# A change to a kernel

A Trainium2 kernel in raw Bass. Each change is traced through the code before it is run; then its result is given, and at the end why.

## The inputs

The reference program's inputs, by name, type and shape:

~~~text
x: float32 [8, 100, 512]
ctx_1024: float32 [8, 722, 512]
L0_xattn_Wq: float32 [512, 512]
L0_xattn_bq: float32 [512]
L0_xattn_Wk: float32 [512, 512]
L0_xattn_bk: float32 [512]
L0_xattn_Wv: float32 [512, 512]
L0_xattn_bv: float32 [512]
L0_xattn_Wo: float32 [512, 512]
L0_xattn_bo: float32 [512]
L0_ffn_theta: float32 [512, 512]
L0_ffn_phi: float32 [512, 512]
L0_ffn_theta_noise: float32 [512, 512]
L0_ffn_phi_noise: float32 [512, 512]
~~~

## The kernel

This version passes the check below. Parts that the changes do not touch are left out, as marked.

~~~python
from contextlib import ExitStack
import concourse.bass as bass
from concourse import mybir
F32 = mybir.dt.float32
BF16 = mybir.dt.bfloat16
F16 = mybir.dt.float16
I32 = mybir.dt.int32
ALU = mybir.AluOpType
ACT = mybir.ActivationFunctionType
AX = mybir.AxisListType.X
P = 128
TWO_PI = 6.283185307179586
TWO_PI_HI = 6.28125
TWO_PI_LO = TWO_PI - TWO_PI_HI
ROUND = 1.5 * 2.0 ** 23
PI_BELOW = 3.1415925
W_SCALE = 64.0
LN_EPS = 1e-5
SUM_TOL = 1e-5
TOP = 48
PIECES = 12
NEWTON_MAX = 28
LOWEST = -3.0e38
class Ring:
    def __init__(self, per_pass):
        self.n, self.per_pass, self.passes = 0, per_pass, 0
    def take(self):
        n = self.n
        self.n += 1
        return n % 2, n, n + self.passes * self.per_pass if self.per_pass else n
def build_kernel(nc, x, ctx_in, Wq, bq, Wk, bk, Wv, bv, Wo, bo, theta, phi, theta_noise, phi_noise, out):
    B, L, D = x.shape
    N = ctx_in.shape[3]
    H = 16
    DH = D // H
    DC = D // P
    G = H // DC
    NC = -(-N // P)
    LAST = N - (NC - 1) * P
    HALF = N // 2
    TH = NC // 2 * L
    SCALE = float(DH) ** -0.5
    NCAND = 8 * PIECES
    cuts = [N * i // PIECES for i in range(PIECES + 1)]
    USES = H + 1 + NC // 2 + 2 + 1 + 1 + DC
    assert D == DC * P and H == DC * G and N == 2 * HALF and NC % 2 == 0 and USES % 2 == 0
    es = ExitStack()
    with es:
        def sb(name, shape, dt=F32):
            return es.enter_context(nc.sbuf_tensor(name, shape, dt))
        def sem(name):
            return es.enter_context(nc.semaphore(name))
# ... lines 53 to 60 left out
        S = sb("S", [P, H, NC * P])
# ... lines 62 to 69 left out
        bo_b = sb("bo_b", [L, D])
        xq, xr, xn, x1, x2n, att = (sb(n, [L, D]) for n in ("xq", "xr", "xn", "x1", "x2n", "att"))
        sq = sb("sq", [L, 2, D])
        cand = sb("cand", [L, G, NCAND])
        top = sb("top", [L, G, TOP])
        topz, csum, gk = (sb(n, [L, G, TOP]) for n in ("topz", "csum", "gk"))
        chain0, inv_k = sb("chain0", [L, G, TOP]), sb("inv_k", [L, G, TOP])
        g_max = sb("g_max", [L, G])
        neg_tau = sb("neg_tau", [L, H])
        row_sum = sb("row_sum", [L, H])
        flag = sb("flag", [L, 2 * G])
        bit, flag_bits = sb("bit", [1, 2 * G]), sb("flag_bits", [1, 2 * G])
        flag_code, flag_i = sb("flag_code", [1, 1]), sb("flag_i", [1, 1], I32)
        again = sb("again", [P, 32])
        againT = sb("againT", [P, 32])
        again_m = sb("again_m", [P, 1])
        again_i = sb("again_i", [P, 1], I32)
        count, inv_count, new_sum, delta = (sb(n, [L, 1]) for n in ("count", "inv_count", "new_sum", "delta"))
        eps_t = sb("eps_t", [L, 1])
        eps_c = eps_t[:, :]
        scratch = cand[:, :, :].rearrange("p g n -> p (g n)").bitcast(BF16)[:, 0:N]
        st1, mv1, sd1 = sb("st1", [L, 6]), sb("mv1", [L, 2]), sb("sd1", [L, 2])
        st2, mv2, sd2 = sb("st2", [L, 6]), sb("mv2", [L, 2]), sb("sd2", [L, 2])
        work = es.enter_context(nc.psum_tensor("work", [P, 2, 2, 512], F32))
        tps = es.enter_context(nc.psum_tensor("tps", [P, 2, 512], F32))
        mix_bank = es.enter_context(nc.psum_tensor("mix_bank", [P, 512], F32))
        flag_bank = es.enter_context(nc.psum_tensor("flag_bank", [P, 512], F32))
        mix_ps, flag_ps = mix_bank[:, 0:L], flag_bank[0:1, 0:2 * G]
# ... lines 98 to 102 left out
        dve_const, angle_step = sem("dve_const"), sem("angle_step")
# ... lines 104 to 110 left out
        s_ready, tau_ready, relu_done = sem("s_ready"), sem("tau_ready"), sem("relu_done")
        flag_ready, flag_sum, verified = sem("flag_ready"), sem("flag_sum"), sem("verified")
        pT_full, pT_ready, mix_full, mix_read = (sem(n) for n in ("pT_full", "pT_ready", "mix_full", "mix_read"))
        att_ready, x1_ready, res_ready = (sem(n) for n in ("att_ready", "x1_ready", "res_ready"))
        find, tau_step, check_step, fix = sem("find"), sem("tau_step"), sem("check_step"), sem("fix")
        scores_seen = sem("scores_seen")
        ln1_stat, ln1_sd, ln1_step, xn_ready = (sem(n) for n in ("ln1_stat", "ln1_sd", "ln1_step", "xn_ready"))
        ln2_stat, ln2_sd, ln2_step, x2n_ready = (sem(n) for n in ("ln2_stat", "ln2_sd", "ln2_step", "x2n_ready"))
        x2T_ready, sq_ready, sqsum_ready, root_ready, y_ready = (
            sem(n) for n in ("x2T_ready", "sq_ready", "sqsum_ready", "root_ready", "y_ready"))
        block = es.enter_context(nc.Block())
        def passes(eng, one_pass, ring=None):
            one_pass(0, True, False)
            if ring:
                ring.passes = 0
                start = ring.n
            with eng.Fori(1, B - 1) as b:
                if ring:
                    ring.passes = b - 1
                one_pass(b, False, False)
            if ring:
                ring.passes = 0
                assert ring.n - start == ring.per_pass
                ring.n = start + (B - 2) * ring.per_pass
            one_pass(B - 1, False, True)
        @block.sync
        def _(sp):
            def load_ctx(b):
                sp.wait_ge(ctx_lo_ready, NC // 2 * b)
                sp.dma_start(ctxT_f[:, :, :],
                             ctx_in[bass.ds(b, 1), :, :, :].rearrange("a p c n -> p (a c) n")).then_inc(in_ctx, 16)
            def load_x(buf, b, done):
                sp.dma_start(buf[:, :], x[bass.ds(b, 1), :, :].rearrange("a l d -> l (a d)")).then_inc(done, 16)
            def weight(dst, src, done):
                sp.dma_start(dst, src.rearrange("(c p) n -> p c n", p=P)).then_inc(done, 16)
            load_x(xq, 0, in_xq)
            sp.dma_start(ctxT_f[:, :, :],
                         ctx_in[0:1, :, :, :].rearrange("a p c n -> p (a c) n")).then_inc(in_ctx, 16)
            for dst, src in ((bq_c, bq), (bk_c, bk), (bv_c, bv)):
                sp.dma_start(dst[:, :], src.rearrange("(m p) -> p m", p=P),
                             allow_slow_non_contiguous=True).then_inc(in_bias, 16)
            sp.dma_start(bo_b[:, :], bo.rearrange("(a n) -> a n", a=1).broadcast_to([L, D])).then_inc(in_bias, 16)
            weight(wq[:, :, :], Wq, in_wq)
            weight(S[:, 0:DC, 0:D], Wk, in_wk)
            weight(S[:, DC:2 * DC, 0:D], Wv, in_wv)
            weight(wcos[:, :, :], theta, in_angle)
            weight(v[:, 0:DC, :], theta_noise, in_angle)
            weight(wsin[:, :, :], phi, in_angle)
            weight(wo[:, :, :], Wo, in_wo)
            sp.wait_ge(xn_ready, 1)
            load_x(xq, 1, in_xq)
            sp.wait_ge(angle_step, 1)
            weight(v[:, 0:DC, :], phi_noise, in_angle)
            def one_pass(b, first, last):
                if not last:
                    if not first:
                        sp.wait_ge(xn_ready, b + 1)
                        load_x(xq, b + 1, in_xq)
                    load_ctx(b + 1)
                if first:
                    load_x(xr, 0, in_xr)
                else:
                    sp.wait_ge(x1_ready, b)
                    load_x(xr, b, in_xr)
                if not first:
                    store(b - 1)
                    sp.wait_ge(stored, 16 * b)
                    sp.sem_inc(store_seen, 1)
            def store(b):
                sp.wait_ge(y_ready, b + 1)
                sp.dma_start(out[bass.ds(b, 1), :, :].rearrange("a l d -> l (a d)"), att[:, :]).then_inc(stored, 16)
            passes(sp, one_pass)
            store(B - 1)
            sp.wait_ge(stored, 16 * B)
# ... lines 185 to 236 left out
            def residual(b):
                pool.wait_ge(in_xr, 16 * (b + 1))
                pool.tensor_tensor(xr[:, :], xr[:, :], bo_b[:, :], ALU.add).then_inc(res_ready, 1)
                pool.wait_ge(res_ready, b + 1)
            prepare(0)
            def one_pass(b, first, last):
                if not last:
                    prepare(b + 1)
                residual(b)
            passes(pool, one_pass)
        @block.tensor
        def _(pe):
            ring = Ring(USES)
            def take():
                return work[:, ring.take()[0], :, :]
            def transpose_x(src, psum):
                for c in range(DC):
                    last = nc.tensor.transpose(psum[:, c * L:(c + 1) * L], src[:, c * P:(c + 1) * P], ident[0:L, 0:L])
                return last
# ... lines 256 to 260 left out
            def project(psum, lhs, w):
                for c in range(DC):
                    last = nc.tensor.matmul(psum, lhs(c), w(c), start=(c == 0), stop=(c == DC - 1))
                return last
            def q_of(b, half, sem_before, value):
                pe.wait_ge(xT_ready, b + 1)
                pe.wait_ge(sem_before, value)
                buf = take()
                for m in (2 * half, 2 * half + 1):
                    last = project(buf[:, 0, m * L:(m + 1) * L],
                                   lambda c: wq[:, c, m * P:(m + 1) * P], lambda c: xT[:, c, :])
                last.then_inc(work_full, 1)
            def k_of(b, m, sem_before, value):
                if m == 0:
                    pe.wait_ge(ctx_lo_ready, NC // 2 * (b + 1))
                pe.wait_ge(sem_before, value)
                buf = take()
                for half in range(2):
                    last = project2(buf[:, half, 0:HALF], lambda c, i: wk2[:, i, c, m * P:(m + 1) * P],
                                    lambda c, j: ctxT2[:, j, c, half * HALF:(half + 1) * HALF])
                last.then_inc(work_full, 1)
            def v_of(b, i, last_pass):
                if i == 0:
                    pe.wait_ge(s_ready, H * (b + 1))
                elif i == 1 and last_pass:
                    pe.wait_ge(att_ready, b)
                elif i == 1:
                    pe.wait_ge(xT_ready, b + 2)
                else:
                    pe.wait_ge(v_ready, NC // 2 * b + i - 1)
                buf = take()
                for j in range(2):
                    kc = 2 * i + j
                    last = project2(buf[:, j, :], lambda c, i: ctxT2[:, i, c, kc * P:(kc + 1) * P],
                                    lambda c, j: wv2[:, j, c, :])
                last.then_inc(work_full, 1)
            def scores(b, h):
                if h % G == 0:
                    pe.wait_ge(k_lo_ready, DC * b + h // G + 1)
                if h < 2:
                    pe.wait_ge(k_f_ready, DC * (b + 1) - 1 + h)
                else:
                    pe.wait_ge(s_ready, H * b + h - 1)
                buf = take()
                for half in range(2):
                    for n, (i, j) in enumerate(((0, 0), (0, 1), (1, 0))):
                        last = nc.tensor.matmul(buf[0:L, half, 0:HALF], qz2[:, i, h // G, h % G, :],
                                                kT2[:, j, h // G, half * HALF:(half + 1) * HALF],
                                                start=(n == 0), stop=(n == 2))
                last.then_inc(work_full, 1)
            def transpose_p(b, g, j):
                if j == 0:
                    pe.wait_ge(verified, 2 * b + g // 2 + 1)
                h = G * g + j
                for half in range(2):
                    if j > 0:
                        pe.wait_ge(pT_ready, 2 * (H * b + h) + half - 1)
                    for c in range(NC // 2):
                        kc = half * NC // 2 + c
                        last = nc.tensor.transpose(tps[:, half, c * L:(c + 1) * L],
                                                   S[0:L, h, kc * P:(kc + 1) * P], ident[0:L, 0:L])
                    last.then_inc(pT_full, 1)
            def mix(b, g):
                pe.wait_ge(pT_ready, 2 * (H * b + G * (g + 1)))
                if g == 0:
                    pe.wait_ge(v_ready, NC // 2 * (b + 1))
                else:
                    pe.wait_ge(mix_read, DC * b + g)
                for kc in range(NC):
                    for j in range(G):
                        h = G * g + j
                        last = nc.tensor.matmul(mix_ps[DH * j:DH * (j + 1), :], v[:, kc, DH * h:DH * (h + 1)],
                                                pT[:, j, kc * L:(kc + 1) * L],
                                                start=(kc == 0), stop=(kc == NC - 1))
                last.then_inc(mix_full, 1)
            def sum_flags(b, part):
                pe.wait_ge(flag_ready, 2 * b + part + 1)
                nc.tensor.matmul(flag_ps, ones[0:L, :], flag[:, :], start=True, stop=True).then_inc(flag_sum, 1)
            def o_part(b, c, buf):
                pe.wait_ge(mix_read, DC * b + c + 1)
                return nc.tensor.matmul(buf[0:L, 0, :], aT[:, c, :], wo[:, c, :], start=(c == 0), stop=(c == DC - 1))
            def o_of(b, buf):
                return [o_part(b, c, buf) for c in range(DC)][-1]
            def xT_of(b, buf):
                pe.wait_ge(xn_ready, b + 1)
                return transpose_x(xn, buf[:, 1, :])
            def x2T_of(b, sem_before, value):
                pe.wait_ge(sem_before, value)
                pe.wait_ge(x2n_ready, b + 1)
                transpose_x(x2n, take()[:, 0, :]).then_inc(work_full, 1)
# ... lines 351 to 367 left out
            def one_pass(b, first, last):
                pe.wait_ge(qz_ready, 2 * G * (b + 1))
                for g in range(DC):
                    for j in range(G):
                        if not first:
                            transpose_p(b - 1, g, j)
                        scores(b, G * g + j)
                        if g == 0 and j == 0 and not first:
                            sum_flags(b - 1, 1)
                    if not first:
                        mix(b - 1, g)
                pe.wait_ge(s_ready, H * (b + 1) - 1)
                buf = take()
                if first:
                    pe.wait_ge(in_wo, 16)
                else:
                    end = o_of(b - 1, buf)
                if not last:
                    end = xT_of(b + 1, buf)
                end.then_inc(work_full, 1)
                for i in range(NC // 2):
                    v_of(b, i, last)
                if not last:
                    q_of(b + 1, 0, v_ready, NC // 2 * b + 2)
                    q_of(b + 1, 1, v_ready, NC // 2 * b + 3)
                if first:
                    k_of(b + 1, 0, q_raw_ready, 2 * (b + 1) + 1)
                    k_of(b + 1, 1, q_raw_ready, 2 * (b + 1) + 2)
                    k_of(b + 1, 2, k_f_ready, DC * (b + 1) + 1)
                    k_of(b + 1, 3, k_f_ready, DC * (b + 1) + 2)
                    sum_flags(b, 0)
                else:
                    if last:
                        x2T_of(b - 1, v_ready, NC // 2 * b + 2)
                    else:
                        x2T_of(b - 1, q_raw_ready, 2 * (b + 1) + 1)
                        k_of(b + 1, 0, q_raw_ready, 2 * (b + 1) + 2)
                    pe.wait_ge(ffn_w, 2)
                    ffn_of(b - 1, v_ready, NC // 2 * (b + 1))
                    sum_flags(b, 0)
                    if not last:
                        k_of(b + 1, 1, k_f_ready, DC * (b + 1) + 1)
                        k_of(b + 1, 2, sq_ready, b)
                        k_of(b + 1, 3, k_f_ready, DC * (b + 1) + 2)
# ... lines 412 to 427 left out
        def _(act):
            ring = Ring(USES)
            def empty():
                slot, n, count_now = ring.take()
                act.wait_ge(work_full, count_now + 1)
                return work[:, slot, :, :]
            def at_start(b):
                return isinstance(b, int) and b == 0
            def copy(dst, src, **kw):
                return nc.scalar.activation(dst, src, ACT.Copy, **kw)
            def q_of(b, half):
                ms = slice(2 * half, 2 * half + 2)
                copy(q_raw[:, ms, :], empty()[:, 0, 2 * half * L:2 * (half + 1) * L].rearrange("p (m l) -> p m l", m=2),
                     scale=SCALE).then_inc(q_raw_ready, 1)
            def ctxT_of(b, i):
                if i == 0:
                    act.wait_ge(in_ctx, 16 * (b + 1))
                at = slice(2 * i * P, min(2 * (i + 1) * P, N))
                copy(ctxT2[:, 0, :, at], ctxT_f[:, :, at]).then_inc(ctx_hi_ready, 1)
            def k_of(b, m):
                src = empty()
                for part, dst in enumerate((kT2[:, 0, m, :], k_f[:, m % 2, :])):
                    if part == 1 and (m > 1 or not at_start(b)):
                        act.wait_ge(k_lo_ready, DC * b + m - 1)
                    last = nc.scalar.activation(dst.rearrange("p (a n) -> p a n", a=2), src[:, :, 0:HALF],
                                                ACT.Identity, bias=bk_c[:, m:m + 1], scale=1.0 / W_SCALE)
                last.then_inc(k_f_ready, 1)
            def v_of(b, i):
                copy(v[:, 2 * i:2 * i + 2, :], empty()[:, :, :], scale=1.0 / W_SCALE).then_inc(v_ready, 1)
            def s_of(b, h):
                copy(S[0:L, h, 0:N].rearrange("p (a n) -> p a n", a=2),
                     empty()[0:L, :, 0:HALF]).then_inc(s_ready, 1)
            def relu(b, h):
                if h % G == 0:
                    act.wait_ge(tau_ready, DC * b + h // G + 1)
                nc.scalar.activation(S[0:L, h, 0:N], S[0:L, h, 0:N], ACT.Relu, bias=neg_tau[:, h:h + 1],
                                     accum_out=row_sum[:, h:h + 1]).then_inc(relu_done, 1)
            def pT_of(b, g, j):
                if g > 0:
                    act.wait_ge(mix_full, DC * b + g)
                for half in range(2):
                    act.wait_ge(pT_full, 2 * (H * b + G * g + j) + half + 1)
                    copy(pT[:, j, half * TH:(half + 1) * TH], tps[:, half, 0:TH]).then_inc(pT_ready, 1)
            def mix_of(b, g):
                act.wait_ge(mix_full, DC * b + g + 1)
                nc.scalar.activation(aT[:, g, :], mix_ps, ACT.Identity, bias=bv_c[:, g:g + 1]).then_inc(mix_read, 1)
            def ln_sd(b, mv, sd, stat, done):
                act.wait_ge(stat, b + 1)
                nc.scalar.activation(sd[:, 0:1], mv[:, 1:2], ACT.Sqrt, bias=eps_c).then_inc(done, 1)
            def squares(b):
                nc.scalar.activation(sq[:, :, :], empty()[0:L, :, :], ACT.Square).then_inc(sq_ready, 1)
            def root(b):
                act.wait_ge(sqsum_ready, b + 1)
                nc.scalar.activation(sq[:, 0, :], sq[:, 1, :], ACT.Sqrt).then_inc(root_ready, 1)
            def x2T_of(b):
                copy(x2T[:, :, :], empty()[:, 0, 0:DC * L].rearrange("p (m l) -> p m l", m=DC))\
                    .then_inc(x2T_ready, 1)
            def sines(i, buf):
                act.wait_ge(angle_ready, i + 1)
                nc.scalar.activation(buf[:, :, :], buf[:, :, :], ACT.Sin).then_inc(ffn_w, 1)
# ... lines 488 to 495 left out
            ln_sd(1, mv1, sd1, ln1_stat, ln1_sd)
            act.wait_ge(in_bias, 64)
            for m in range(DC):
                k_of(0, m)
            def one_pass(b, first, last):
                if first:
                    act.wait_ge(split_ready, 2)
                for g in range(DC):
                    for j in range(G):
                        if not first:
                            pT_of(b - 1, g, j)
                        s_of(b, G * g + j)
                        if g == 0 and j == 0 and not first and not last:
                            ln_sd(b + 1, mv1, sd1, ln1_stat, ln1_sd)
                        if g == DC - 1 and not first:
                            relu(b, j)
                    if not first:
                        mix_of(b - 1, g)
                src = empty()
                if not first:
                    if last:
                        act.wait_ge(stored, 16 * (b - 1))
                    copy(att[:, :], src[0:L, 0, :]).then_inc(att_ready, 1)
                if not last:
                    copy(xT[:, :, :], src[:, 1, 0:DC * L].rearrange("p (m l) -> p m l", m=DC)).then_inc(xT_ready, 1)
                if first:
                    act.wait_ge(angle_step, 9)
                for i in range(NC // 2):
                    if not first:
                        relu(b, G + i)
                    v_of(b, i)
                    if not last:
                        ctxT_of(b + 1, i)
                    if first:
                        relu(b, i)
                    if i == 1 and first:
                        sines(0, wcos)
                        sines(1, wsin)
                if first:
                    relu(b, G - 1)
                    q_of(b + 1, 0)
                    q_of(b + 1, 1)
                    for m in range(DC):
                        k_of(b + 1, m)
                        relu(b, G + m)
                    for h in range(2 * G, H):
                        relu(b, h)
                else:
                    ln_sd(b - 1, mv2, sd2, ln2_stat, ln2_sd)
                    relu(b, 2 * G - 1)
                    if not last:
                        q_of(b + 1, 0)
                        q_of(b + 1, 1)
                    relu(b, 2 * G)
                    x2T_of(b - 1)
                    relu(b, 2 * G + 1)
                    if not last:
                        k_of(b + 1, 0)
                    relu(b, 2 * G + 2)
                    relu(b, 2 * G + 3)
                    squares(b - 1)
                    root(b - 1)
                    for m in range(1, DC):
                        relu(b, 3 * G + m - 1)
                        if m == DC - 1:
                            relu(b, 3 * G + m)
                        if not last:
                            k_of(b + 1, m)
            passes(act, one_pass, ring)
            b = B - 1
            for g in range(DC):
                for j in range(G):
                    pT_of(b, g, j)
                mix_of(b, g)
            act.wait_ge(stored, 16 * (B - 1))
            copy(att[:, :], empty()[0:L, 0, :]).then_inc(att_ready, 1)
            ln_sd(b, mv2, sd2, ln2_stat, ln2_sd)
            x2T_of(b)
            squares(b)
            root(b)
        @block.vector
        def _(dve):
            FIND = G + G * (2 * TOP // 8 - 1)
            def layer_norm(b, src, in_wait, stats, mv, sd, dst, stat, sd_done, step, done):
                dve.sem_clear(step)
                in_wait()
                nc.vector.bn_stats(stats[:, :], src[:, :]).then_inc(step, 1)
                dve.wait_ge(step, 1)
                nc.vector.bn_aggr(mv[:, :], stats[:, :]).then_inc(stat, 1)
                dve.wait_ge(sd_done, b + 1)
                nc.vector.reciprocal(sd[:, 1:2], sd[:, 0:1]).then_inc(step, 1)
                dve.wait_ge(step, 2)
                nc.vector.tensor_scalar(dst[:, :], src[:, :], mv[:, 0:1], sd[:, 1:2],
                                        ALU.subtract, ALU.mult).then_inc(done, 1)
            def ln1(b):
                layer_norm(b, xq, lambda: dve.wait_ge(in_xq, 16 * (b + 1)), st1, mv1, sd1, xn,
                           ln1_stat, ln1_sd, ln1_step, xn_ready)
            def thresholds(b, g):
                base = step = 0
                dve.wait_ge(s_ready, H * b + G * (g + 1))
                dve.sem_inc(scores_seen, 1)
                dve.sem_clear(find)
                dve.sem_clear(tau_step)
                for j in range(G):
                    h = G * g + j
                    for i in range(PIECES):
                        last = nc.vector.max(cand[:, j, 8 * i:8 * i + 8], S[0:L, h, cuts[i]:cuts[i + 1]])
                    last.then_inc(find, 1)
                n = G
                for r in range(TOP // 8):
                    for j in range(G):
                        dve.wait_ge(find, base + n - G + j + 1)
                        nc.vector.max(top[:, j, 8 * r:8 * r + 8], cand[:, j, :]).then_inc(find, 1)
                    n += G
                    if r < TOP // 8 - 1:
                        for j in range(G):
                            dve.wait_ge(find, base + n - G + j + 1)
                            nc.vector.match_replace(cand[:, j, :], top[:, j, 8 * r:8 * r + 8], cand[:, j, :],
                                                    LOWEST).then_inc(find, 1)
                        n += G
                assert n == FIND
                dve.wait_ge(find, base + FIND)
                nc.vector.tensor_tensor(topz[:, :, :], top[:, :, :], top[:, :, 0:1].broadcast_to([L, G, TOP]),
                                        ALU.subtract).then_inc(tau_step, 1)
                dve.wait_ge(tau_step, step + 1)
                flat = lambda t: t[:, :, :].rearrange("p g k -> p (g k)")
                nc.vector.tensor_tensor_scan(flat(csum), flat(chain0), flat(topz), 0.0,
                                             ALU.mult, ALU.add).then_inc(tau_step, 1)
                dve.wait_ge(tau_step, step + 2)
                nc.vector.scalar_tensor_tensor(flat(gk), flat(csum), -1.0, flat(inv_k),
                                               ALU.add, ALU.mult).then_inc(tau_step, 1)
                dve.wait_ge(tau_step, step + 3)
                nc.vector.reduce_max(g_max[:, :], gk[:, :, :], AX).then_inc(tau_step, 1)
                dve.wait_ge(tau_step, step + 4)
                nc.vector.scalar_tensor_tensor(neg_tau[:, G * g:G * (g + 1)], g_max[:, :], -1.0, top[:, :, 0],
                                               ALU.mult, ALU.subtract).then_inc(tau_ready, 1)
            def newton(h, n, total):
                p = S[0:L, h, 0:N]
                nc.vector.tensor_scalar(scratch[:, :], p, 0.0, None, ALU.is_gt, ALU.add,
                                        accum_out=count[:, :]).then_inc(fix, 1)
                dve.wait_ge(fix, n + 1)
                nc.vector.reciprocal(inv_count[:, :], count[:, :]).then_inc(fix, 1)
                dve.wait_ge(fix, n + 2)
                nc.vector.scalar_tensor_tensor(delta[:, :], total, -1.0, inv_count[:, :],
                                               ALU.add, ALU.mult).then_inc(fix, 1)
                dve.wait_ge(fix, n + 3)
                nc.vector.tensor_scalar(delta[:, :], delta[:, :], 0.0, None, ALU.max).then_inc(fix, 1)
                dve.wait_ge(fix, n + 4)
                nc.vector.scalar_tensor_tensor(p, p, delta[:, :], chain0[:, 0, 0:1].broadcast_to([L, N]),
                                               ALU.subtract, ALU.max, accum_out=new_sum[:, :]).then_inc(fix, 1)
                dve.wait_ge(fix, n + 5)
                return n + 5
            def refine(h):
                dve.sem_clear(fix)
                n = newton(h, 0, row_sum[:, h:h + 1])
                n = newton(h, n, new_sum[:, :])
                nc.vector.tensor_scalar(again[0:L, 0:1], new_sum[:, :], 1.0 + SUM_TOL, None, ALU.is_gt).then_inc(fix, 1)
                dve.wait_ge(fix, n + 1)
                nc.vector.transpose(againT[:, :], again[:, :]).then_inc(fix, 1)
                dve.wait_ge(fix, n + 2)
                nc.vector.reduce_max(again_m[:, :], againT[:, :], AX).then_inc(fix, 1)
                dve.wait_ge(fix, n + 3)
                nc.vector.tensor_copy(again_i[:, :], again_m[:, :]).then_inc(fix, 1)
                dve.wait_ge(fix, n + 4)
                left = [dve.value_load(again_i[32 * q:32 * q + 1, 0:1], min_val=0, max_val=1) for q in range(P // 32)]
                with dve.If(left[0] + left[1] + left[2] + left[3] > 0):
                    with dve.Fori(0, NEWTON_MAX) as _:
                        dve.sem_clear(fix)
                        newton(h, 0, new_sum[:, :])
            def mark(b, part):
                dve.wait_ge(relu_done, H * b + 2 * G * (part + 1))
                nc.vector.tensor_scalar(flag[:, :], row_sum[:, 2 * G * part:2 * G * (part + 1)], 1.0 + SUM_TOL, None,
                                        ALU.is_gt).then_inc(flag_ready, 1)
            def settle(b, part):
                dve.sem_clear(check_step)
                dve.wait_ge(flag_sum, 2 * b + part + 1)
                nc.vector.tensor_scalar(flag_bits[:, :], flag_ps, 0.5, None, ALU.is_gt).then_inc(check_step, 1)
                dve.wait_ge(check_step, 1)
                nc.vector.scalar_tensor_tensor(flag_bits[:, :], flag_bits[:, :], 1.0, bit[:, :], ALU.mult, ALU.mult,
                                               accum_out=flag_code[:, :]).then_inc(check_step, 1)
                dve.wait_ge(check_step, 2)
                nc.vector.tensor_copy(flag_i[:, :], flag_code[:, :]).then_inc(check_step, 1)
                dve.wait_ge(check_step, 3)
                todo = dve.value_load(flag_i[0:1, 0:1], min_val=0, max_val=2 ** (2 * G) - 1)
                with dve.If(todo > 0):
                    for n in range(2 * G):
                        with dve.If((todo >> n) & 1 > 0):
                            refine(2 * G * part + n)
                dve.sem_inc(verified, 1)
            def tail1(b):
                def x1_of():
                    dve.wait_ge(att_ready, b + 1)
                    dve.wait_ge(res_ready, b + 1)
                    nc.vector.tensor_tensor(x1[:, :], att[:, :], xr[:, :], ALU.add).then_inc(x1_ready, 1)
                    dve.wait_ge(x1_ready, b + 1)
                layer_norm(b, x1, x1_of, st2, mv2, sd2, x2n, ln2_stat, ln2_sd, ln2_step, x2n_ready)
            def sum_squares(b):
                dve.wait_ge(sq_ready, b + 1)
                nc.vector.tensor_tensor(sq[:, 1, :], sq[:, 0, :], sq[:, 1, :], ALU.add).then_inc(sqsum_ready, 1)
            def tail2(b):
                dve.wait_ge(root_ready, b + 1)
                nc.vector.tensor_tensor(att[:, :], x1[:, :], sq[:, 0, :], ALU.add).then_inc(y_ready, 1)
            def angles(i, w, shift):
                n = [4 * i]
                turns = pT[:, :, :].rearrange("p g n -> p (g n)")[:, 0:DC * D].rearrange("p (c n) -> p c n", c=DC)
                def link(ins):
                    ins.then_inc(angle_step, 1)
                    n[0] += 1
                    dve.wait_ge(angle_step, n[0])
                n[0] = 8 * i
                link(nc.vector.tensor_tensor(w[:, :, :], w[:, :, :], v[:, 0:DC, :], ALU.add))
                link(nc.vector.tensor_scalar(turns, w[:, :, :], shift, 1.0 / TWO_PI, ALU.add, ALU.mult))
                link(nc.vector.tensor_scalar(turns, turns, ROUND, None, ALU.add))
                link(nc.vector.tensor_scalar(turns, turns, ROUND, None, ALU.subtract))
                link(nc.vector.scalar_tensor_tensor(w[:, :, :], turns, -TWO_PI_HI, w[:, :, :], ALU.mult, ALU.add))
                link(nc.vector.scalar_tensor_tensor(w[:, :, :], turns, -TWO_PI_LO, w[:, :, :], ALU.mult, ALU.add))
                link(nc.vector.tensor_scalar(w[:, :, :], w[:, :, :], shift, PI_BELOW, ALU.add, ALU.min))
                link(nc.vector.tensor_scalar(w[:, :, :], w[:, :, :], -PI_BELOW, None, ALU.max))
                dve.sem_inc(angle_ready, 1)
            nc.vector.memset(chain0[:, :, 1:TOP], 1.0)
            nc.vector.memset(chain0[:, :, 0:1], 0.0)
            nc.vector.memset(again[:, :], 0.0)
            for n in range(2 * G):
                nc.vector.memset(bit[:, n:n + 1], float(2 ** n))
            for k in range(TOP):
                last = nc.vector.memset(inv_k[:, :, k:k + 1], 1.0 / (k + 1))
            last.then_inc(dve_const, 1)
            nc.vector.memset(eps_c, LN_EPS).then_inc(dve_const, 2)
            dve.wait_ge(dve_const, 3)
            ln1(0)
            for n, (w2, heads, loaded) in enumerate(((wk2, slice(0, DC), in_wk), (wv2, slice(DC, 2 * DC), in_wv))):
                dve.wait_ge(loaded, 16)
                nc.vector.tensor_scalar(w2[:, 0, :, :], S[:, heads, 0:D], W_SCALE, None,
                                        ALU.mult).then_inc(weight_step, 1)
                dve.wait_ge(weight_step, n + 1)
                nc.vector.scalar_tensor_tensor(w2[:, 1, :, :], S[:, heads, 0:D], W_SCALE, w2[:, 0, :, :],
                                               ALU.mult, ALU.subtract).then_inc(split_ready, 1)
            ln1(1)
            dve.wait_ge(in_angle, 48)
            angles(0, wcos, TWO_PI / 4)
            dve.wait_ge(in_angle, 64)
            angles(1, wsin, 0.0)
            def one_pass(b, first, last):
                if not first:
                    mark(b - 1, 1)
                if not first and not last:
                    ln1(b + 1)
                if not first:
                    settle(b - 1, 1)
                thresholds(b, 0)
                thresholds(b, 1)
                thresholds(b, 2)
                if not first:
                    tail1(b - 1)
                mark(b, 0)
                thresholds(b, 3)
                if not first:
                    sum_squares(b - 1)
                settle(b, 0)
                if not first:
                    tail2(b - 1)
# ... lines 757 to 762 left out
_INS = ["x", "ctx_1024", "L0_xattn_Wq", "L0_xattn_bq", "L0_xattn_Wk", "L0_xattn_bk", "L0_xattn_Wv", "L0_xattn_bv",
        "L0_xattn_Wo", "L0_xattn_bo", "L0_ffn_theta", "L0_ffn_phi", "L0_ffn_theta_noise", "L0_ffn_phi_noise"]
def kernel(**inputs):
# ... lines 766 to 770 left out
    for name in _INS:
# ... lines 772 to 776 left out
        args.append(nc.dram_tensor(f"in_{name}", a.shape, mybir.dt.from_np(a.dtype), kind="ExternalInput").ap())
    args.append(nc.dram_tensor("out_y", inputs["x"].shape, F32, kind="ExternalOutput").ap())
# ... lines 779 to 782 left out
~~~

## The check

Each version is built for the chip and then run in the instruction-level simulator with its race detector on. The run must end, and the outputs must be finite and agree with the reference within bounds. A version can fail by a data race, a semaphore race, a deadlock, NaN or inf, wrong values, a read of memory that it has not written, or a refusal by the build. The simulator fills memory that was never written with NaN and refuses most reads of bytes that still belong to an earlier tile.

## Change 1, to the kernel above

~~~diff
--- before.py
+++ after.py
@@ -17,10 +17,9 @@
 W_SCALE = 64.0
 LN_EPS = 1e-5
 SUM_TOL = 1e-5
-TOP = 48
 PIECES = 12
+RANKS = (3, 5, 8, 8)
 NEWTON_MAX = 28
-LOWEST = -3.0e38
 class Ring:
     def __init__(self, per_pass):
         self.n, self.per_pass, self.passes = 0, per_pass, 0
@@ -70,16 +69,14 @@
         bo_b = sb("bo_b", [L, D])
         xq, xr, xn, x1, x2n, att = (sb(n, [L, D]) for n in ("xq", "xr", "xn", "x1", "x2n", "att"))
         sq = sb("sq", [L, 2, D])
-        cand = sb("cand", [L, G, NCAND])
-        top = sb("top", [L, G, TOP])
-        topz, csum, gk = (sb(n, [L, G, TOP]) for n in ("topz", "csum", "gk"))
-        chain0, inv_k = sb("chain0", [L, G, TOP]), sb("inv_k", [L, G, TOP])
-        g_max = sb("g_max", [L, G])
+        cand = sb("cand", [L, 2 * G, NCAND])
+        dif, over = sb("dif", [L, 2 * G, NCAND]), sb("over", [L, 2 * G, NCAND], BF16)
+        tau_t, f_sum, count_g = (sb(n, [L, 2 * G]) for n in ("tau_t", "f_sum", "count_g"))
+        zero = sb("zero", [L, 1])
         neg_tau = sb("neg_tau", [L, H])
         row_sum = sb("row_sum", [L, H])
         flag = sb("flag", [L, 2 * G])
-        bit, flag_bits = sb("bit", [1, 2 * G]), sb("flag_bits", [1, 2 * G])
-        flag_code, flag_i = sb("flag_code", [1, 1]), sb("flag_i", [1, 1], I32)
+        flag_i, any_i = sb("flag_i", [1, 2 * G], I32), sb("any_i", [1, 1], I32)
         again = sb("again", [P, 32])
         againT = sb("againT", [P, 32])
         again_m = sb("again_m", [P, 1])
@@ -87,7 +84,7 @@
         count, inv_count, new_sum, delta = (sb(n, [L, 1]) for n in ("count", "inv_count", "new_sum", "delta"))
         eps_t = sb("eps_t", [L, 1])
         eps_c = eps_t[:, :]
-        scratch = cand[:, :, :].rearrange("p g n -> p (g n)").bitcast(BF16)[:, 0:N]
+        scratch = dif[:, :, :].rearrange("p g n -> p (g n)").bitcast(BF16)[:, 0:N]
         st1, mv1, sd1 = sb("st1", [L, 6]), sb("mv1", [L, 2]), sb("sd1", [L, 2])
         st2, mv2, sd2 = sb("st2", [L, 6]), sb("mv2", [L, 2]), sb("sd2", [L, 2])
         work = es.enter_context(nc.psum_tensor("work", [P, 2, 2, 512], F32))
@@ -112,7 +109,7 @@
         flag_ready, flag_sum, verified = sem("flag_ready"), sem("flag_sum"), sem("verified")
         pT_full, pT_ready, mix_full, mix_read = (sem(n) for n in ("pT_full", "pT_ready", "mix_full", "mix_read"))
         att_ready, x1_ready, res_ready = (sem(n) for n in ("att_ready", "x1_ready", "res_ready"))
-        find, tau_step, check_step, fix = sem("find"), sem("tau_step"), sem("check_step"), sem("fix")
+        found, tau_step, check_step, fix = sem("found"), sem("tau_step"), sem("check_step"), sem("fix")
         scores_seen = sem("scores_seen")
         ln1_stat, ln1_sd, ln1_step, xn_ready = (sem(n) for n in ("ln1_stat", "ln1_sd", "ln1_step", "xn_ready"))
         ln2_stat, ln2_sd, ln2_step, x2n_ready = (sem(n) for n in ("ln2_stat", "ln2_sd", "ln2_step", "x2n_ready"))
@@ -372,7 +369,7 @@
                         if not first:
                             transpose_p(b - 1, g, j)
                         scores(b, G * g + j)
-                        if g == 0 and j == 0 and not first:
+                        if g == 0 and j == G - 1 and not first:
                             sum_flags(b - 1, 1)
                     if not first:
                         mix(b - 1, g)
@@ -458,8 +455,8 @@
                 copy(S[0:L, h, 0:N].rearrange("p (a n) -> p a n", a=2),
                      empty()[0:L, :, 0:HALF]).then_inc(s_ready, 1)
             def relu(b, h):
-                if h % G == 0:
-                    act.wait_ge(tau_ready, DC * b + h // G + 1)
+                if h % (2 * G) == 0:
+                    act.wait_ge(tau_ready, 2 * b + h // (2 * G) + 1)
                 nc.scalar.activation(S[0:L, h, 0:N], S[0:L, h, 0:N], ACT.Relu, bias=neg_tau[:, h:h + 1],
                                      accum_out=row_sum[:, h:h + 1]).then_inc(relu_done, 1)
             def pT_of(b, g, j):
@@ -505,10 +502,8 @@
                         if not first:
                             pT_of(b - 1, g, j)
                         s_of(b, G * g + j)
-                        if g == 0 and j == 0 and not first and not last:
+                        if g == 1 and j == G - 1 and not first and not last:
                             ln_sd(b + 1, mv1, sd1, ln1_stat, ln1_sd)
-                        if g == DC - 1 and not first:
-                            relu(b, j)
                     if not first:
                         mix_of(b - 1, g)
                 src = empty()
@@ -521,46 +516,36 @@
                 if first:
                     act.wait_ge(angle_step, 9)
                 for i in range(NC // 2):
-                    if not first:
-                        relu(b, G + i)
                     v_of(b, i)
                     if not last:
                         ctxT_of(b + 1, i)
-                    if first:
-                        relu(b, i)
+                    for h in range(3 * i, min(3 * i + 3, 2 * G)):
+                        relu(b, h)
                     if i == 1 and first:
                         sines(0, wcos)
                         sines(1, wsin)
                 if first:
-                    relu(b, G - 1)
                     q_of(b + 1, 0)
                     q_of(b + 1, 1)
                     for m in range(DC):
                         k_of(b + 1, m)
-                        relu(b, G + m)
                     for h in range(2 * G, H):
                         relu(b, h)
                 else:
                     ln_sd(b - 1, mv2, sd2, ln2_stat, ln2_sd)
-                    relu(b, 2 * G - 1)
                     if not last:
                         q_of(b + 1, 0)
                         q_of(b + 1, 1)
-                    relu(b, 2 * G)
                     x2T_of(b - 1)
-                    relu(b, 2 * G + 1)
                     if not last:
                         k_of(b + 1, 0)
-                    relu(b, 2 * G + 2)
-                    relu(b, 2 * G + 3)
                     squares(b - 1)
                     root(b - 1)
                     for m in range(1, DC):
-                        relu(b, 3 * G + m - 1)
-                        if m == DC - 1:
-                            relu(b, 3 * G + m)
                         if not last:
                             k_of(b + 1, m)
+                        for h in range(2 * G + 3 * (m - 1), min(2 * G + 3 * m, H)):
+                            relu(b, h)
             passes(act, one_pass, ring)
             b = B - 1
             for g in range(DC):
@@ -575,7 +560,6 @@
             root(b)
         @block.vector
         def _(dve):
-            FIND = G + G * (2 * TOP // 8 - 1)
             def layer_norm(b, src, in_wait, stats, mv, sd, dst, stat, sd_done, step, done):
                 dve.sem_clear(step)
                 in_wait()
@@ -590,47 +574,62 @@
             def ln1(b):
                 layer_norm(b, xq, lambda: dve.wait_ge(in_xq, 16 * (b + 1)), st1, mv1, sd1, xn,
                            ln1_stat, ln1_sd, ln1_step, xn_ready)
-            def thresholds(b, g):
-                base = step = 0
+            def maxes(b, g):
                 dve.wait_ge(s_ready, H * b + G * (g + 1))
                 dve.sem_inc(scores_seen, 1)
-                dve.sem_clear(find)
+                for j in range(G):
+                    for i in range(PIECES):
+                        last = nc.vector.max(cand[:, G * (g % 2) + j, 8 * i:8 * i + 8],
+                                             S[0:L, G * g + j, cuts[i]:cuts[i + 1]])
+                return last
+            def thresholds(b, part):
+                dve.sem_clear(found)
                 dve.sem_clear(tau_step)
-                for j in range(G):
-                    h = G * g + j
-                    for i in range(PIECES):
-                        last = nc.vector.max(cand[:, j, 8 * i:8 * i + 8], S[0:L, h, cuts[i]:cuts[i + 1]])
-                    last.then_inc(find, 1)
-                n = G
-                for r in range(TOP // 8):
-                    for j in range(G):
-                        dve.wait_ge(find, base + n - G + j + 1)
-                        nc.vector.max(top[:, j, 8 * r:8 * r + 8], cand[:, j, :]).then_inc(find, 1)
-                    n += G
-                    if r < TOP // 8 - 1:
-                        for j in range(G):
-                            dve.wait_ge(find, base + n - G + j + 1)
-                            nc.vector.match_replace(cand[:, j, :], top[:, j, 8 * r:8 * r + 8], cand[:, j, :],
-                                                    LOWEST).then_inc(find, 1)
-                        n += G
-                assert n == FIND
-                dve.wait_ge(find, base + FIND)
-                nc.vector.tensor_tensor(topz[:, :, :], top[:, :, :], top[:, :, 0:1].broadcast_to([L, G, TOP]),
-                                        ALU.subtract).then_inc(tau_step, 1)
-                dve.wait_ge(tau_step, step + 1)
-                flat = lambda t: t[:, :, :].rearrange("p g k -> p (g k)")
-                nc.vector.tensor_tensor_scan(flat(csum), flat(chain0), flat(topz), 0.0,
-                                             ALU.mult, ALU.add).then_inc(tau_step, 1)
-                dve.wait_ge(tau_step, step + 2)
-                nc.vector.scalar_tensor_tensor(flat(gk), flat(csum), -1.0, flat(inv_k),
-                                               ALU.add, ALU.mult).then_inc(tau_step, 1)
-                dve.wait_ge(tau_step, step + 3)
-                nc.vector.reduce_max(g_max[:, :], gk[:, :, :], AX).then_inc(tau_step, 1)
-                dve.wait_ge(tau_step, step + 4)
-                nc.vector.scalar_tensor_tensor(neg_tau[:, G * g:G * (g + 1)], g_max[:, :], -1.0, top[:, :, 0],
-                                               ALU.mult, ALU.subtract).then_inc(tau_ready, 1)
-            def newton(h, n, total):
-                p = S[0:L, h, 0:N]
+                maxes(b, 2 * part)
+                if part == 0:
+                    yield
+                maxes(b, 2 * part + 1).then_inc(found, 1)
+                yield
+                pieces = cand[:, :, :].rearrange("p g (i r) -> p g i r", r=8)
+                dve.wait_ge(found, 1)
+                nc.vector.tensor_reduce(f_sum[:, :], pieces[:, :, :, 0:2], mybir.AxisListType.XY,
+                                        ALU.add).then_inc(tau_step, 1)
+                dve.wait_ge(tau_step, 1)
+                nc.vector.tensor_scalar(tau_t[:, :], f_sum[:, :], -1.0, 1.0 / (2 * PIECES), ALU.add,
+                                        ALU.mult).then_inc(tau_step, 1)
+                n = 2
+                for ranks in RANKS:
+                    E = PIECES * ranks
+                    t4 = tau_t[:, :].rearrange("p (g a c) -> p g a c", a=1, c=1)
+                    dve.wait_ge(tau_step, n)
+                    nc.vector.tensor_tensor(dif[:, :, 0:E].rearrange("p g (i r) -> p g i r", r=ranks),
+                                            pieces[:, :, :, 0:ranks], t4.broadcast_to([L, 2 * G, PIECES, ranks]),
+                                            ALU.subtract).then_inc(tau_step, 1)
+                    dve.wait_ge(tau_step, n + 1)
+                    nc.vector.tensor_scalar(over[:, :, 0:E], dif[:, :, 0:E], 0.0, None, ALU.is_ge)\
+                        .then_inc(tau_step, 1)
+                    nc.vector.tensor_scalar(dif[:, :, 0:E], dif[:, :, 0:E], 0.0, None, ALU.max).then_inc(tau_step, 1)
+                    dve.wait_ge(tau_step, n + 2)
+                    nc.vector.tensor_tensor(over[:, :, 0:E // 2], over[:, :, 0:E // 2], over[:, :, E // 2:E],
+                                            ALU.add).then_inc(tau_step, 1)
+                    dve.wait_ge(tau_step, n + 4)
+                    nc.vector.reduce_sum(count_g[:, :], over[:, :, 0:E // 2], AX).then_inc(tau_step, 1)
+                    dve.wait_ge(tau_step, n + 3)
+                    nc.vector.reduce_sum(f_sum[:, :], dif[:, :, 0:E], AX).then_inc(tau_step, 1)
+                    dve.wait_ge(tau_step, n + 5)
+                    nc.vector.tensor_scalar(count_g[:, :], count_g[:, :], 1.0, None, ALU.max).then_inc(tau_step, 1)
+                    dve.wait_ge(tau_step, n + 7)
+                    nc.vector.reciprocal(count_g[:, :], count_g[:, :]).then_inc(tau_step, 1)
+                    dve.wait_ge(tau_step, n + 8)
+                    nc.vector.scalar_tensor_tensor(f_sum[:, :], f_sum[:, :], -1.0, count_g[:, :], ALU.add,
+                                                   ALU.mult).then_inc(tau_step, 1)
+                    dve.wait_ge(tau_step, n + 9)
+                    nc.vector.tensor_tensor(tau_t[:, :], tau_t[:, :], f_sum[:, :], ALU.add).then_inc(tau_step, 1)
+                    n += 10
+                dve.wait_ge(tau_step, n)
+                nc.vector.tensor_scalar(neg_tau[:, 2 * G * part:2 * G * (part + 1)], tau_t[:, :], -1.0, None,
+                                        ALU.mult).then_inc(tau_ready, 1)
+            def newton(p, n, total):
                 nc.vector.tensor_scalar(scratch[:, :], p, 0.0, None, ALU.is_gt, ALU.add,
                                         accum_out=count[:, :]).then_inc(fix, 1)
                 dve.wait_ge(fix, n + 1)
@@ -641,14 +640,15 @@
                 dve.wait_ge(fix, n + 3)
                 nc.vector.tensor_scalar(delta[:, :], delta[:, :], 0.0, None, ALU.max).then_inc(fix, 1)
                 dve.wait_ge(fix, n + 4)
-                nc.vector.scalar_tensor_tensor(p, p, delta[:, :], chain0[:, 0, 0:1].broadcast_to([L, N]),
+                nc.vector.scalar_tensor_tensor(p, p, delta[:, :], zero[:, :].broadcast_to([L, N]),
                                                ALU.subtract, ALU.max, accum_out=new_sum[:, :]).then_inc(fix, 1)
                 dve.wait_ge(fix, n + 5)
                 return n + 5
             def refine(h):
+                p = S[0:L, bass.ds(h, 1), 0:N].rearrange("p a n -> p (a n)")
                 dve.sem_clear(fix)
-                n = newton(h, 0, row_sum[:, h:h + 1])
-                n = newton(h, n, new_sum[:, :])
+                n = newton(p, 0, row_sum[:, bass.ds(h, 1)])
+                n = newton(p, n, new_sum[:, :])
                 nc.vector.tensor_scalar(again[0:L, 0:1], new_sum[:, :], 1.0 + SUM_TOL, None, ALU.is_gt).then_inc(fix, 1)
                 dve.wait_ge(fix, n + 1)
                 nc.vector.transpose(againT[:, :], again[:, :]).then_inc(fix, 1)
@@ -661,7 +661,7 @@
                 with dve.If(left[0] + left[1] + left[2] + left[3] > 0):
                     with dve.Fori(0, NEWTON_MAX) as _:
                         dve.sem_clear(fix)
-                        newton(h, 0, new_sum[:, :])
+                        newton(p, 0, new_sum[:, :])
             def mark(b, part):
                 dve.wait_ge(relu_done, H * b + 2 * G * (part + 1))
                 nc.vector.tensor_scalar(flag[:, :], row_sum[:, 2 * G * part:2 * G * (part + 1)], 1.0 + SUM_TOL, None,
@@ -669,18 +669,15 @@
             def settle(b, part):
                 dve.sem_clear(check_step)
                 dve.wait_ge(flag_sum, 2 * b + part + 1)
-                nc.vector.tensor_scalar(flag_bits[:, :], flag_ps, 0.5, None, ALU.is_gt).then_inc(check_step, 1)
-                dve.wait_ge(check_step, 1)
-                nc.vector.scalar_tensor_tensor(flag_bits[:, :], flag_bits[:, :], 1.0, bit[:, :], ALU.mult, ALU.mult,
-                                               accum_out=flag_code[:, :]).then_inc(check_step, 1)
+                nc.vector.tensor_copy(flag_i[:, :], flag_ps).then_inc(check_step, 1)
+                nc.vector.reduce_max(any_i[:, :], flag_ps, AX).then_inc(check_step, 1)
                 dve.wait_ge(check_step, 2)
-                nc.vector.tensor_copy(flag_i[:, :], flag_code[:, :]).then_inc(check_step, 1)
-                dve.wait_ge(check_step, 3)
-                todo = dve.value_load(flag_i[0:1, 0:1], min_val=0, max_val=2 ** (2 * G) - 1)
+                todo = dve.value_load(any_i[0:1, 0:1], min_val=0, max_val=L)
                 with dve.If(todo > 0):
-                    for n in range(2 * G):
-                        with dve.If((todo >> n) & 1 > 0):
-                            refine(2 * G * part + n)
+                    with dve.Fori(0, 2 * G) as n:
+                        rows = dve.value_load(flag_i[0:1, bass.ds(n, 1)], min_val=0, max_val=L)
+                        with dve.If(rows > 0):
+                            refine(n + 2 * G * part)
                 dve.sem_inc(verified, 1)
             def tail1(b):
                 def x1_of():
@@ -712,14 +709,8 @@
                 link(nc.vector.tensor_scalar(w[:, :, :], w[:, :, :], shift, PI_BELOW, ALU.add, ALU.min))
                 link(nc.vector.tensor_scalar(w[:, :, :], w[:, :, :], -PI_BELOW, None, ALU.max))
                 dve.sem_inc(angle_ready, 1)
-            nc.vector.memset(chain0[:, :, 1:TOP], 1.0)
-            nc.vector.memset(chain0[:, :, 0:1], 0.0)
             nc.vector.memset(again[:, :], 0.0)
-            for n in range(2 * G):
-                nc.vector.memset(bit[:, n:n + 1], float(2 ** n))
-            for k in range(TOP):
-                last = nc.vector.memset(inv_k[:, :, k:k + 1], 1.0 / (k + 1))
-            last.then_inc(dve_const, 1)
+            nc.vector.memset(zero[:, :], 0.0).then_inc(dve_const, 1)
             nc.vector.memset(eps_c, LN_EPS).then_inc(dve_const, 2)
             dve.wait_ge(dve_const, 3)
             ln1(0)
@@ -736,19 +727,24 @@
             dve.wait_ge(in_angle, 64)
             angles(1, wsin, 0.0)
             def one_pass(b, first, last):
+                steps = thresholds(b, 0)
+                next(steps)
                 if not first:
                     mark(b - 1, 1)
                 if not first and not last:
                     ln1(b + 1)
                 if not first:
                     settle(b - 1, 1)
-                thresholds(b, 0)
-                thresholds(b, 1)
-                thresholds(b, 2)
+                next(steps)
+                for _ in steps:
+                    pass
+                steps = thresholds(b, 1)
+                next(steps)
                 if not first:
                     tail1(b - 1)
                 mark(b, 0)
-                thresholds(b, 3)
+                for _ in steps:
+                    pass
                 if not first:
                     sum_squares(b - 1)
                 settle(b, 0)
~~~

### Trace

1. The diff in order.
 - Constants: `TOP` and `LOWEST` go, `RANKS = (3, 5, 8, 8)` arrives.
 - Buffers: `cand` doubles to 2G heads; `dif`, `over` (BF16), `tau_t`, `f_sum`, `count_g`, `zero` and `any_i` are new; `top`, `topz`, `csum`, `gk`, `chain0`, `inv_k`, `g_max`, `bit`, `flag_bits`, `flag_code` go; `flag_i` becomes [1, 2G].
 - `scratch` now aliases `dif`. Semaphore `find` becomes `found`.
 - PE: `sum_flags(b - 1, 1)` moves from j = 0 to j = G-1 of g = 0.
 - ACT: `relu` waits for `tau_ready` once per 8 heads; the relus are redistributed; `ln_sd(b + 1)` moves to g = 1, j = G-1.
 - DVE: `thresholds` becomes a generator over half the heads with four Newton steps. `newton` and `refine` take a dynamic head, `settle` loops with `Fori`, and `one_pass` is reordered.

2. Removed names. `chain0` was read in `newton`, which now reads `zero[:, :].broadcast_to([L, N])`. `zero` is memset before `dve.wait_ge(dve_const, 3)`, and the increments 1 and 2 still total 3. No printed line reads the other removed buffers.

3. Space and alias. Added bytes per partition: `cand` 1536, `dif` 3072, `over` 1536. Removed: six buffers of 768 = 4608. Growth is about 1.6 KiB; the total cannot be formed from the printed lines. `scratch` needs N BF16 elements. The old `cand` (384 floats) gave 768, the new `dif` gives 1536, so it fits.

4. Newton semaphore counts. The XY reduce gives `tau_step` 1 and `tau_t` gives 2, so n = 2.
 - First trip: subtract →3; `is_ge` →4; max →5; half add →6 (waits n+2 = 4, the `is_ge`); count →7 (waits 6); `f_sum` →8 (waits 5, the max on `dif`); count max →9 (waits 7); reciprocal →10 (waits 9); step →11 (waits 10, so 8 is covered); `tau_t` →12 (waits 11).
 - n becomes 12, and the next subtract waits 12. After four trips n = 42, awaited before `neg_tau`. Every read of a fresh value has a wait on its writer, and no count is unreachable.

5. Is there a hazard where max writes `dif` in place just after `is_ge` reads it, with no wait between? DVE is strict FIFO, and the Trainium skill's VectorE page says the next op does not start until the pipe empties. Its warning concerns a read after a write. Here the earlier instruction only reads `dif`, and its inputs are consumed by then. The half add touches only `over`, so it may run behind the max. Likely not a race, though the page does not say how the race detector judges such a pair.

6. Clears. `sem_clear(tau_step)` follows the wait for 42, which is the last increment. `found` is awaited at 1 before its next clear. `maxes(b, 2 * part)` has no increment, but the last max of the second group follows it in the same FIFO, and the wait on `found` covers both. Part 1 overwrites `cand` after part 0's final subtract has been awaited.

7. Shapes. `pieces` is [L, 8, 12, 8], and `pieces[:, :, :, 0:2]` reduced over XY gives [L, 8]. For rank 3, E = 36 and the half is 18; for 5, 60 and 30; for 8, 96 and 48. All stay inside 96. `t4` is [L, 8, 1, 1] broadcast to [L, 8, 12, ranks]. Three free dimensions on each operand match the three-pattern, 3-D layout that the skill names, provided the partition is counted apart. `over` holds 0, 1 or 2, exact in BF16, and its sum lands in F32.

8. Values. The starting tau is (sum of 24 − 1)/24, a lower bound on the true threshold. Ranks 2 ⊂ 3 ⊂ 5 ⊂ 8 are nested, so each sum of excesses is at least 1 up to rounding, and each step raises tau without overshooting. A row still above 1 + 1e-5 is flagged and refined. If more than eight survivors lie in one piece, the sum is too large and is flagged as well. `count_g` is clamped at 1 before the reciprocal, so no infinity arises.

9. PE and DVE at the start of pass b. DVE now first waits for `s_ready` 16b+4, and only then runs `mark(b - 1, 1)`. PE issues `scores(b, 0..3)` before `sum_flags`, because of `j == G - 1`. Its transposes for g = 0 wait for `verified` 2(b−1)+1, given by `settle(b - 1, 0)` in the previous pass. ACT's `s_of(b, 3)` depends on nothing later. With the old place (j = 0) this would have been a cycle; with the new one it is open.

10. Can `ln1(b + 1)` block for ever? DVE waits there for `ln1_sd`, now issued after `s_of(b, 7)`, and `settle(b - 1, 1)` comes later. PE at g = 1 waits for `verified` 2(b−1)+0+1, already given. Only g = 2 needs 2(b−1)+2. `mix(b - 1, 0)` needs `pT_ready` and `v_ready` from earlier work, so ACT reaches g = 1, j = 3.

11. Relu coverage. The old code used `relu(b, G + i)` for i < NC//2 and then `2 * G - 1`, so NC//2 = 3. New trips: 0–2, 3–5, 6–7. First pass: then 8–15. Later passes: m = 1 gives 8–10, m = 2 gives 11–13, m = 3 gives 14–15. `relu_done` rises by 16 a pass in head order, as `mark` expects. `tau_ready` rises by 2 a pass: heads 0 and 8 wait for 2b+1 and 2b+2.

12. Middle and end of a pass. `tail1(b - 1)` waits for `att_ready`, copied before any relu of pass b, and for `ln2_sd`, which follows relu 7. Relu 7 needs only tau part 0, already issued. `mark(b, 0)` needs relus 0–7. `root(b - 1)` waits for `sum_squares`, which follows part 1; part 1 needs no relu of heads 8–15. PE's `sum_flags(b, 0)` follows `ffn_of`, and `settle(b, 0)` comes after `sum_squares`. Relu 8 comes last on ACT. The first pass has the same shape: relus 0–7, then q and k, then 8–15.

13. `scores_seen` still gets four increments a pass, all before `tail1`. No printed line waits for it.

14. Does removing early relus lose an ordering of ACT's `att` copy behind `tail2(b - 2)`? ACT's `pT_of(b - 1, 2, 0)` depends on `verified` from `settle(b - 1, 1)`, later on DVE than `tail2(b - 2)`. That ordering remains. No printed line waits for `store_seen`.

15. `neg_tau` part 0 of pass b is written after `mark(b - 1, 1)` waited for all 16 relus. `refine` for heads 8–15 in `settle(b - 1, 1)` writes S when ACT has written at most heads 0–7 of pass b. `s_of(b, 8)` is held by `verified`.

16. `settle`. Both reads of `flag_ps` are by DVE from PSUM, and the next `sum_flags` is gated by a later `mark`. `check_step` reaches 2 before `value_load`. Flag sums lie in 0..L, matching `max_val=L`. `reduce_max` writes an I32 tile from F32: a max, not an accumulation; the Trainium skill does not say that a build refuses it. The dynamic `bass.ds(n, 1)` load and `S[0:L, bass.ds(h, 1), 0:N]` move only along the free dimension; partitions remain static.

17. Weighing. No certain fault is found. The riskiest new access is the in-place max on `dif` behind `is_ge`, with no wait between; next come the dynamic-index `refine` and the integer max, which rest on the builder. The most delicate wait, `mark` behind `maxes(b, 0)`, is closed by `if g == 0 and j == G - 1 and not first`. The forecast is a pass.

Verdict before the run: it passes the check (chance of passing: 75 in 100).

### Result

The version passed the check. It also gave the right result on a Trainium2 chip.

## Why change 1 passed

A near version deadlocked:

~~~text
DeadlockException: Deadlock detected!
simulate(): machine quiescent with 21 timeline(s) still parked — deadlock:
  core 0 I-1044: parked on SemWait { wait: SyncWait { sync_type: semaphore, id: 136, ant_name: Some("verified"), wait_mode: sem_ge_reg, wait_value: None, wait_reg: Some("PE_tmp_885") }, receive_overhead_ns: 29 }
  core 0 I-236: parked on SemWait { wait: SyncWait { sync_type: semaphore, id: 122, ant_name: Some("ctx_hi_ready"), wait_mode: sem_ge_reg, wait_value: None, wait_reg: Some("Pool_tmp_233") }, receive_overhead_ns: 35 }
[cut]
~~~

From that version to this one:

~~~diff
--- before.py
+++ after.py
@@ -503,5 +503,5 @@
                             pT_of(b - 1, g, j)
                         s_of(b, G * g + j)
-                        if g == 2 and j == 0 and not first and not last:
+                        if g == 1 and j == G - 1 and not first and not last:
                             ln_sd(b + 1, mv1, sd1, ln1_stat, ln1_sd)
                     if not first:
~~~

The order most easily broken is the one around `ln1(b + 1)` on DVE. In `one_pass`, DVE runs `ln1(b + 1)` before `settle(b - 1, 1)`, and `layer_norm` stops at `dve.wait_ge(sd_done, b + 1)` until ACT issues `ln_sd(b + 1, mv1, sd1, ln1_stat, ln1_sd)`.

This version issues it at `g == 1 and j == G - 1`, behind work that needs only `verified` 2(b−1)+1, which the previous pass's `settle(b - 1, 0)` gave.

The near version issued it at `g == 2 and j == 0`, after `pT_of(b - 1, 2, 0)`. That waits for `pT_full` from `transpose_p(b - 1, 2, 0)`, and PE first needs `pe.wait_ge(verified, 2 * b + g // 2 + 1)`, which is 2(b−1)+2. Only `settle(b - 1, 1)` gives that value, and DVE is still inside `ln1`.

The message shows I-1044 parked on `verified` through a `PE_tmp` register, which fits this cycle. I-236, parked on `ctx_hi_ready`, is likely downstream: ACT reaches `ctxT_of` only after the head loop. The message prints only two of 21 timelines, so the ACT and DVE links come from the code. The rule also comes from the code: an engine must not wait for something issued only after its own later increment.

The trace in hindsight. The forecast was right. Step 10 decided it, naming the `ln1_sd` wait and the `verified` value behind g = 2; step 9 rightly found the similar cycle that the move of `sum_flags(b - 1, 1)` avoids.

Two details are false. Step 10 says "Only g = 2 needs 2(b−1)+2", but `g // 2` is 1 for g = 3 too, so both wait for that value. Step 12 says "Relu 8 comes last on ACT", but relu 8 only opens the last group; heads 9 to 15 follow it. Neither alters the outcome. Step 5 states its rule too broadly: the page it cites adds that an op that is not held starts earlier. The passing run, with the race detector on, reports no race on that pair.

Steps 16 and 17 left the builder's acceptance of the integer `reduce_max` and the dynamic indices open; the passing build settles that. The reported chip run, not the simulator pass, gives the right result there.

To carry over. When an engine's in-order work is rearranged around a two-engine exchange such as `ln1_stat` and `ln1_sd`, check that everything the answering engine waits for before it replies is given by work ahead of the asking engine's wait.
